# Full GNN layer in raw Bass: pre-norm, two projected node tables, windowed edge aggregation over sorted destinations, and the residual output

A Trainium2 kernel in raw Bass, reviewed for correctness before it was run.

## The reference

~~~python
import numpy as np
import jax
import jax.numpy as jnp
def _softmax(x, axis=-1):
    return jax.nn.softmax(x, axis=axis)
def _gelu(x):
    return jax.nn.gelu(x, approximate=True)
def _silu(x):
    return jax.nn.silu(x)
def _sigmoid(x):
    return jax.nn.sigmoid(x)
def _layernorm(x, axis=-1, eps=1e-05):
    m = jnp.mean(x, axis=axis, keepdims=True)
    v = jnp.var(x, axis=axis, keepdims=True)
    return (x - m) / jnp.sqrt(v + eps)
def _scatter_add(tgt, idx, src, axis=0):
    return tgt.at[idx].add(src)
def _segment_sum(src, seg, n):
    return jax.ops.segment_sum(src, seg, n)
kernel_name = 'mk_gnn_preln_d1_gnn_r8_ac0864'
def setup_inputs(seed: int=0):
    np.random.seed(seed)
    _w = jnp.asarray
    def _rec_inputs():
        import jax
        import jax.numpy as jnp
        _gk = jax.random.key(seed)
        x = -0.0005121 + 1.001 * jax.random.normal(jax.random.fold_in(_gk, 1), (12500, 64), jnp.float32)
        src = jax.random.randint(jax.random.fold_in(_gk, 2), (200000,), 0, 12500, jnp.int32)
        dst = jnp.minimum((12500 * jax.random.uniform(jax.random.fold_in(_gk, 3), (200000,)) ** 2.0).astype(jnp.int32), 99999)
        _o = jnp.argsort(dst, stable=True)
        src = src[_o]
        dst = dst[_o]
        return (x, src, dst)
    x, src, dst = _rec_inputs()
    def _L0_gnn_setup():
        import jax, jax.numpy as jnp
        import numpy as np
        N_NODES = 6250
        N_EDGES = 100000
        D_FEAT = 64
        D_HID = 128
        key = jax.random.key(seed)
        k_hid, k_w1, k_w2, k_src, k_dst = jax.random.split(key, 5)
        hid = jax.random.normal(k_hid, (N_NODES, D_FEAT), dtype=jnp.float32)
        W1 = jax.random.normal(k_w1, (2 * D_FEAT, D_HID), dtype=jnp.float32) * (1.0 / np.sqrt(2 * D_FEAT))
        b1 = jnp.zeros((D_HID,), dtype=jnp.float32)
        W2 = jax.random.normal(k_w2, (D_HID, D_FEAT), dtype=jnp.float32) * (1.0 / np.sqrt(D_HID))
        b2 = jnp.zeros((D_FEAT,), dtype=jnp.float32)
        src_idx = jax.random.randint(k_src, (N_EDGES,), 0, N_NODES, dtype=jnp.int64 if jax.config.jax_enable_x64 else jnp.int32)
        dst_idx = jax.random.randint(k_dst, (N_EDGES,), 0, N_NODES, dtype=jnp.int64 if jax.config.jax_enable_x64 else jnp.int32)
        return {'hid': hid, 'W1': W1, 'b1': b1, 'W2': W2, 'b2': b2, 'src_idx': src_idx, 'dst_idx': dst_idx}
    _L0_gnn_all = _L0_gnn_setup()
    _L0_gnn_in = {k: v for k, v in _L0_gnn_all.items() if k in ('W1', 'b1', 'W2', 'b2')}
    del _L0_gnn_all
    return {'x': x, 'src': src, 'dst': dst, 'L0_gnn_W1': _L0_gnn_in['W1'], 'L0_gnn_b1': _L0_gnn_in['b1'], 'L0_gnn_W2': _L0_gnn_in['W2'], 'L0_gnn_b2': _L0_gnn_in['b2']}
def reference(x, src, dst, L0_gnn_W1, L0_gnn_b1, L0_gnn_W2, L0_gnn_b2):
    import jax
    import jax.numpy as jnp
    def _L0_gnn_ref(hid, W1, b1, W2, b2, src_idx, dst_idx):
        import jax, jax.numpy as jnp
        import numpy as np
        N_NODES = 6250
        N_EDGES = 100000
        D_FEAT = 64
        D_HID = 128
        n_nodes = hid.shape[0]
        e = jnp.concatenate([hid[src_idx], hid[dst_idx]], axis=1)
        m = jax.nn.relu(e @ W1 + b1) @ W2 + b2
        s = jax.ops.segment_sum(m, dst_idx, num_segments=n_nodes)
        cnt = jax.ops.segment_sum(jnp.ones((m.shape[0],), dtype=m.dtype), dst_idx, num_segments=n_nodes)
        return s / jnp.maximum(cnt, 1.0)[:, None]
    h = jnp.maximum(_layernorm(x, axis=-1), 0.0)
    x = x + _L0_gnn_ref(h, L0_gnn_W1, L0_gnn_b1, L0_gnn_W2, L0_gnn_b2, src, dst)
    return x
_drawn_inputs = setup_inputs
def setup_inputs(seed=0):
    import zlib
    import numpy as np
    out = dict(_drawn_inputs(seed))
    spreads = {'L0_gnn_b1': (0.0, 0.1), 'L0_gnn_b2': (0.0, 0.1)}
    factors = {}
    for name, (base, spread) in spreads.items():
        noise = np.random.default_rng([zlib.crc32(name.encode()), seed]).standard_normal(out[name].shape)
        drawn = base * np.exp(spread * noise) if base else spread * noise
        out[name] = jnp.asarray(drawn.astype(out[name].dtype))
    for name, factor in factors.items():
        out[name] = (out[name] * factor).astype(out[name].dtype)
    return out
~~~

## The kernel

A first version; none has passed the check yet.

The kernel projects the normalised features once per node into a source table P and a destination table Q (with b1 added), so that each edge needs only relu(P[src] + Q[dst]). Edges go in quads of 512. P rows are gathered by index, while Q rows come from a 64-row window at the lowest destination of each 256 edges and are spread with a 0/1 matmul. A second 0/1 matmul sums the edges of a window into a hidden-by-node accumulator and a count row in SBUF. W2, b2, the division by the count and the residual are applied once per node at the end, and all five engines are ordered by hand-written semaphores with rings of 6 and 3.

~~~python
from contextlib import ExitStack
import concourse.bass as bass
from concourse import mybir
F32 = mybir.dt.float32
I32 = mybir.dt.int32
ALU = mybir.AluOpType
ACT = mybir.ActivationFunctionType
AX = mybir.AxisListType
NODES, FEAT, HID, EDGES = 12500, 64, 128, 200000
EPS = 1e-5
NP = 125
NT = NODES // NP
GT = 10
GROUPS = NT // GT
SPLIT = 112
WIN = 64
PAIRS = -(-EDGES // 256)
FULL = EDGES // 256
REST = EDGES - FULL * 256
PT = -(-PAIRS // 128)
QUADS = -(-PAIRS // 2)
CHUNKS = -(-EDGES // 128)
RING = 6
MID = 3
PAD = 65535
ACOLS = 12800
BT = 7
BATCHES = -(-NT // BT)
LEAD = 4
def gnn_kernel(nc, x, src, dst, W1, b1, W2, b2, out):
    p_table = nc.dram_tensor("p_table", [NODES, HID], F32).ap()
    q_table = nc.dram_tensor("q_table", [NODES + WIN, HID], F32).ap()
    ctx = ExitStack()
    with ctx:
        def sb(name, shape, dt=F32):
            return ctx.enter_context(nc.sbuf_tensor(name, shape, dt))
        def sem(name):
            return ctx.enter_context(nc.semaphore(name))
        ident = sb("ident", [128, 128])
        columns = sb("columns", [128, WIN])
        part = sb("part", [128, 1])
        ones = sb("ones", [128, 1])
        w1 = sb("w1", [128, 2, 2, HID])
        b1_all = sb("b1_all", [NP, HID])
        w2 = sb("w2", [HID, FEAT + 1])
        b2_one = sb("b2_one", [1, FEAT + 1])
        xs = sb("xs", [NP, NT, FEAT])
        area = sb("area", [128, ACOLS])
        count = area[0:1, :]
        centred = [area[0:NP, k * 640:(k + 1) * 640].rearrange("p (t f) -> p t f", t=GT) for k in (0, 1)]
        squares = [area[0:NP, (2 + k) * 640:(3 + k) * 640].rearrange("p (t f) -> p t f", t=GT) for k in (0, 1)]
        hs = [area[0:NP, (4 + k) * 640:(5 + k) * 640].rearrange("p (t f) -> p t f", t=GT) for k in (0, 1)]
        ht = [area[:, 3840 + k * 640:3840 + k * 640 + 5 * NP].rearrange("p (i n) -> p i n", i=5) for k in (0, 1)]
        p_stage = [area[0:NP, 5120 + k * 1280:6400 + k * 1280].rearrange("p (t h) -> p t h", t=GT) for k in (0, 1)]
        q_stage = [area[0:NP, 7680 + k * 1280:8960 + k * 1280].rearrange("p (t h) -> p t h", t=GT) for k in (0, 1)]
        stats = sb("stats", [NP, 2, 6, GT])
        acc = sb("acc", [128, ACOLS])
        NE = PT * 256
        src_i = acc[:, 0:NE].bitcast(I32).rearrange("p (t e) -> p t e", t=PT)
        dst_i = acc[:, NE:2 * NE].bitcast(I32).rearrange("p (t e) -> p t e", t=PT)
        src_f = acc[:, 2 * NE:3 * NE].rearrange("p (t e) -> p t e", t=PT)
        dst_f = acc[:, 3 * NE:4 * NE].rearrange("p (t e) -> p t e", t=PT)
        low = sb("low", [128, PT])
        base = sb("base", [128, PT * 128])
        base_i = sb("base_i", [1, PT * 128], I32)
        node_of = sb("node_of", [WIN, PT * 128])
        src_e = sb("src_e", [128, PT * 256], I32)
        rel_e = sb("rel_e", [128, PT * 256])
        idx = sb("idx", [128, RING, 4], I32)
        g = sb("g", [128, RING, 4 * HID])
        qw = sb("qw", [WIN, RING, 2, HID])
        dst_b = sb("dst_b", [WIN, RING, 512], I32)
        spread = sb("spread", [WIN, MID, 4, 128])
        member = sb("member", [128, MID, 4, WIN])
        z = sb("z", [128, MID, 4 * HID])
        r = sb("r", [128, MID, 4 * HID])
        recip = sb("recip", [NP, 2, 2, BT])
        zero_rows = z[0:WIN, 0, 0:HID]
        bank = [ctx.enter_context(nc.psum_tensor(f"bank{i}", [128, 512], F32)) for i in range(8)]
        def sems(names):
            return [sem(n) for n in names.split()]
        consts, pads, w1_zero, zeroed, w_in, b1_in, w2_in, src_in, dst_in, q_pad = sems(
            "consts pads w1_zero zeroed w_in b1_in w2_in src_in dst_in q_pad")
        cast_done, low_done, base_psum, base_done, windows, dst_psum, src_psum, dst_table, src_table = sems(
            "cast_done low_done base_psum base_done windows dst_psum src_psum dst_table src_table")
        x_in = [sem(f"x_in{n}") for n in range(GROUPS)]
        sum_done, mean_done, centred_done, sq_done, ss_done, var_done, std_done, rstd_done, h_done = sems(
            "sum_done mean_done centred_done sq_done ss_done var_done std_done rstd_done h_done")
        ht_psum, ht_done, p_psum, p_staged, q_psum, q_staged = sems(
            "ht_psum ht_done p_psum p_staged q_psum q_staged")
        p_out, q_out = [sem("p_out0"), sem("p_out1")], [sem("q_out0"), sem("q_out1")]
        idx_ready, masks, zq_done, z_done, r_done, u_psum, u_step = sems(
            "idx_ready masks zq_done z_done r_done u_psum u_step")
        gathered = [sem(f"gathered{k}") for k in range(RING)]
        window_in = [sem(f"window_in{k}") for k in range(RING)]
        o_psum, most_done, recip_done, res_done = sems("o_psum most_done recip_done res_done")
        out_done = sem("out_done")
        block = ctx.enter_context(nc.Block())
        x_v = x.rearrange("(p t) f -> p t f", t=NT)
        out_v = out.rearrange("(p t) f -> p t f", t=NT)
        p_v = p_table.rearrange("(p t) h -> p t h", t=NT)
        q_v = q_table[0:NODES, :].rearrange("(p t) h -> p t h", t=NT)
        def columns_of(table, t0, tiles):
            return table[:, 256 * t0:256 * (t0 + tiles)].rearrange("e (t p h) -> e t h p", t=tiles, h=2)
        def of_bank(b, tiles):
            return bank[b][:, 0:256 * tiles].rearrange("e (t h p) -> e t h p", t=tiles, h=2)
        def rounds(eng, first, last, size, step):
            whole = (last - first) // size
            with eng.Fori(0, whole) as i:
                for j in range(first, first + size):
                    step(i * size + j, j % size, i + j // size)
            for n in range(first + whole * size, last):
                step(n, n % size, n // size)
        def chunks_of(n):
            return CHUNKS - 4 * n if isinstance(n, int) and n == QUADS - 1 else 4
        def done(n):
            return n + (1 + RING)
        def summed(n):
            return 4 * n + 4 * (1 + RING)
        @block.sync
        def _(sp):
            def load_edges(what, to, loaded):
                at = (PT - 1) * 128 * 256
                rows = FULL - (PT - 1) * 128
                sp.dma_start(to[:, 0:PT - 1, :],
                             what[0:at].rearrange("(t p e) -> p t e", p=128, e=256)).then_inc(loaded, 16)
                sp.dma_start(to[0:rows, PT - 1, :],
                             what[at:at + rows * 256].rearrange("(p e) -> p e", e=256)).then_inc(loaded, 16)
                sp.dma_start(to[rows:rows + 1, PT - 1, 0:REST],
                             what[FULL * 256:EDGES].rearrange("(p e) -> p e", p=1)).then_inc(loaded, 16)
            for n in range(GROUPS):
                s = slice(n * GT, (n + 1) * GT)
                sp.dma_start(xs[0:SPLIT, s, :], x_v[0:SPLIT, s, :]).then_inc(x_in[n], 16)
                sp.dma_start(xs[SPLIT:NP, s, :], x_v[SPLIT:NP, s, :]).then_inc(x_in[n], 16)
                if n == 1:
                    sp.wait_ge(pads, 2)
                    load_edges(dst, dst_i, dst_in)
                    load_edges(src, src_i, src_in)
            def store_tables(n, k, use):
                s = bass.ds(n * GT, GT)
                sp.wait_ge(p_staged, n * 3 + 3)
                sp.dma_start(p_v[0:SPLIT, s, :], p_stage[k][0:SPLIT]).then_inc(p_out[k], 16)
                sp.dma_start(p_v[SPLIT:NP, s, :], p_stage[k][SPLIT:NP]).then_inc(p_out[k], 16)
                sp.wait_ge(q_staged, n * 3 + 3)
                sp.dma_start(q_v[0:SPLIT, s, :], q_stage[k][0:SPLIT]).then_inc(q_out[k], 16)
                sp.dma_start(q_v[SPLIT:NP, s, :], q_stage[k][SPLIT:NP]).then_inc(q_out[k], 16)
            sp.wait_ge(zeroed, 1)
            sp.dma_start(q_table[NODES:NODES + WIN, :], zero_rows[:, :]).then_inc(q_pad, 16)
            rounds(sp, 0, GROUPS, 2, store_tables)
            for k in (0, 1):
                sp.wait_ge(q_out[k], 16 * GROUPS)
            sp.wait_ge(q_pad, 16)
            sp.wait_ge(windows, 2)
            def load_window(n, k, use):
                sp.wait_ge(zq_done, done(n - RING))
                for j in (0, 1):
                    at = sp.value_load(base_i[0:1, bass.ds(n * 2 + j, 1)], min_val=0, max_val=NODES)
                    sp.dma_start(qw[:, k, j, :], q_table[bass.ds(at, WIN), :]).then_inc(window_in[k], 16)
                edges = 512 if chunks_of(n) == 4 else EDGES - n * 512
                sp.dma_start(dst_b[:, k, 0:edges],
                             dst[bass.ds(n * 512, edges)].rearrange("(o e) -> o e", o=1).to_broadcast([WIN, edges]))\
                    .then_inc(window_in[k], 16)
            rounds(sp, 0, QUADS, RING, load_window)
            for b in range(BATCHES):
                s = slice(BT * b, min(BT * (b + 1), NT))
                sp.wait_ge(res_done, NT if b == BATCHES - 1 else BT * (b + 1))
                sp.dma_start(out_v[0:SPLIT, s, :], xs[0:SPLIT, s, :]).then_inc(out_done, 16)
                sp.dma_start(out_v[SPLIT:NP, s, :], xs[SPLIT:NP, s, :]).then_inc(out_done, 16)
            sp.wait_ge(out_done, 32 * BATCHES)
        @block.gpsimd
        def _(pool):
            nc.gpsimd.memset(dst_i[:, PT - 1, :], PAD).then_inc(pads, 1)
            nc.gpsimd.memset(src_i[:, PT - 1, :], 0).then_inc(pads, 1)
            nc.gpsimd.memset(w1[:, :, :, :], 0.0).then_inc(w1_zero, 1)
            nc.gpsimd.memset(ident[:, :], 0.0).then_inc(consts, 1)
            pool.wait_ge(consts, 1)
            nc.gpsimd.affine_select(out=ident[:, :], in_=ident[:, :], compare_op=ALU.not_equal, fill=1.0,
                                    base=0, pattern=[[-1, 128]], channel_multiplier=1).then_inc(consts, 1)
            nc.gpsimd.iota(columns[:, :], pattern=[[1, WIN]], base=0, channel_multiplier=0,
                           allow_small_or_imprecise_dtypes=True).then_inc(consts, 1)
            nc.gpsimd.iota(part[:, :], pattern=[[0, 1]], base=0, channel_multiplier=1,
                           allow_small_or_imprecise_dtypes=True).then_inc(consts, 1)
            nc.gpsimd.memset(ones[:, :], 1.0).then_inc(consts, 1)
            nc.gpsimd.memset(w2[:, FEAT:FEAT + 1], 0.0).then_inc(consts, 1)
            nc.gpsimd.memset(b2_one[:, FEAT:FEAT + 1], 1.0).then_inc(consts, 1)
            nc.gpsimd.memset(zero_rows[:, :], 0.0).then_inc(zeroed, 1)
            pool.wait_ge(dst_in, 48)
            nc.gpsimd.tensor_copy(dst_f, dst_i).then_inc(cast_done, 1)
            pool.wait_ge(src_in, 48)
            nc.gpsimd.tensor_copy(src_f, src_i).then_inc(cast_done, 1)
            pool.wait_ge(cast_done, 2)
            pool.wait_ge(src_table, 4)
            pool.wait_ge(dst_table, 4)
            nc.gpsimd.memset(acc[:, :], 0.0).then_inc(u_step, 4 * RING)
            pool.wait_ge(p_out[1], 16 * GROUPS)
            def gather(n, k, use):
                pool.wait_ge(p_out[0], 16 * GROUPS)
                pool.wait_ge(idx_ready, n + 1)
                pool.wait_ge(z_done, done(n - RING))
                for j in range(chunks_of(n)):
                    nc.gpsimd.indirect_dma_start(
                        out=g[:, k, j * HID:(j + 1) * HID], out_offset=None, in_=p_table,
                        in_offset=bass.IndirectOffsetOnAxis(ap=idx[:, k, j:j + 1], axis=0)).then_inc(gathered[k], 16)
            rounds(pool, 0, QUADS, RING, gather)
        @block.scalar
        def _(act):
            act.wait_ge(w1_zero, 1)
            for half in (0, 1):
                act.dma_start(w1[FEAT * half:FEAT * (half + 1), half, :, :], W1.rearrange("(a f) h -> f a h", a=2)).then_inc(w_in, 16)
            act.dma_start(b1_all[:, :], b1.rearrange("(o h) -> o h", o=1).to_broadcast([NP, HID])).then_inc(b1_in, 16)
            act.dma_start(w2[:, 0:FEAT], W2).then_inc(w2_in, 16)
            act.dma_start(b2_one[:, 0:FEAT], b2.rearrange("(o f) -> o f", o=1)).then_inc(w2_in, 16)
            act.wait_ge(base_psum, 1)
            nc.scalar.copy(base[:, 0:512], bank[2][:, :]).then_inc(base_done, 1)
            nc.scalar.copy(base[:, 512:PT * 128], bank[3][:, 0:PT * 128 - 512]).then_inc(base_done, 1)
            for m in range(4):
                tiles = min(2, PT - 2 * m)
                act.wait_ge(src_psum, m + 1)
                nc.scalar.copy(columns_of(src_e, 2 * m, tiles), of_bank(4 + m, tiles)).then_inc(src_table, 1)
            def std_of(n, k):
                act.wait_ge(centred_done, n + 1)
                nc.scalar.activation(squares[k], centred[k], ACT.Square).then_inc(sq_done, 1)
                act.wait_ge(var_done, n + 1)
                nc.scalar.activation(stats[:, k, 3, :], stats[:, k, 2, :], ACT.Sqrt).then_inc(std_done, 1)
            def ht_of(n, k):
                act.wait_ge(ht_psum, n + 1)
                nc.scalar.copy(ht[k][:, 0:4, :],
                               bank[0][:, 0:4 * NP].rearrange("p (i n) -> p i n", i=4)).then_inc(ht_done, 1)
                nc.scalar.copy(ht[k][:, 4, :], bank[1][:, 0:NP]).then_inc(ht_done, 1)
            def p_of(n, k, use):
                act.wait_ge(p_psum, n + 1)
                act.wait_ge(p_out[k], use * 32)
                for m in range(3):
                    w = min(4, GT - 4 * m)
                    nc.scalar.copy(p_stage[k][:, 4 * m:4 * m + w, :],
                                   bank[2 + m][0:NP, 0:HID * w].rearrange("p (t h) -> p t h", t=w)).then_inc(p_staged, 1)
            rounds(act, 0, GROUPS, 2, lambda n, k, use: (std_of(n, k), ht_of(n, k), p_of(n, k, use)))
            def copy_indices(n, k, use):
                act.wait_ge(gathered[k], use * 64)
                nc.scalar.copy(idx[:, k, :], src_e[:, bass.ds(n * 4, 4)]).then_inc(idx_ready, 1)
            act.sem_inc(r_done, RING)
            for n in range(LEAD):
                copy_indices(n, n, 0)
            def relu(n, k, use):
                w = HID * chunks_of(n)
                act.wait_ge(z_done, done(n))
                act.wait_ge(u_psum, done(n - MID))
                nc.scalar.activation(r[:, k % MID, 0:w], z[:, k % MID, 0:w], ACT.Relu).then_inc(r_done, 1)
            def indices_and_relu(n, k, use):
                if not isinstance(n, int) or n + LEAD < QUADS:
                    copy_indices(n + LEAD, (k + LEAD) % RING, use + (k + LEAD) // RING)
                relu(n, k, use)
            rounds(act, 0, QUADS, RING, indices_and_relu)
        @block.vector
        def _(dve):
            dve.wait_ge(cast_done, 1)
            nc.vector.tensor_reduce(low[:, :], dst_f, AX.X, ALU.min).then_inc(low_done, 1)
            dve.wait_ge(base_done, 2)
            dve.wait_ge(consts, 7)
            nc.vector.tensor_copy(base_i[:, :], base[0:1, :]).then_inc(windows, 1)
            nc.vector.tensor_scalar(node_of[:, :], base[0:WIN, :], part[0:WIN, :], None, ALU.add).then_inc(windows, 1)
            for m in range(4):
                tiles = min(2, PT - 2 * m)
                dve.wait_ge(dst_psum, m + 1)
                w = base[:, 256 * m:256 * m + 128 * tiles].rearrange("e (t o p) -> e t o p", t=tiles, o=1)
                nc.vector.tensor_tensor(columns_of(rel_e, 2 * m, tiles), of_bank(4 + m, tiles),
                                        w.to_broadcast([128, tiles, 2, 128]), ALU.subtract).then_inc(dst_table, 1)
            def centre(n, k, use):
                xg = xs[:, bass.ds(n * GT, GT), :]
                mean = stats[:, k, 1, :]
                nc.vector.tensor_reduce(stats[:, k, 0, :], xg, AX.X, ALU.add).then_inc(sum_done, 1)
                dve.wait_ge(sum_done, n + 1)
                nc.vector.tensor_scalar(mean, stats[:, k, 0, :], 1.0 / FEAT, None, ALU.mult).then_inc(mean_done, 1)
                dve.wait_ge(mean_done, n + 1)
                nc.vector.tensor_tensor(centred[k], xg, mean.unsqueeze(2).to_broadcast([NP, GT, FEAT]),
                                        ALU.subtract).then_inc(centred_done, 1)
            def normalise(n, k, use):
                total, var, std, rstd = (stats[:, k, m, :] for m in (5, 2, 3, 4))
                dve.wait_ge(sq_done, n + 1)
                nc.vector.tensor_reduce(total, squares[k], AX.X, ALU.add).then_inc(ss_done, 1)
                dve.wait_ge(ss_done, n + 1)
                nc.vector.tensor_scalar(var, total, 1.0 / FEAT, EPS, ALU.mult, ALU.add).then_inc(var_done, 1)
                dve.wait_ge(std_done, n + 1)
                nc.vector.reciprocal(rstd, std).then_inc(rstd_done, 1)
                dve.wait_ge(rstd_done, n + 1)
                dve.wait_ge(ht_psum, n - 1 if not isinstance(n, int) or n else 0)
                nc.vector.scalar_tensor_tensor(hs[k], centred[k], 0.0, rstd.unsqueeze(2).to_broadcast([NP, GT, FEAT]),
                                               ALU.max, ALU.mult).then_inc(h_done, 1)
            def q_of(n, k, use):
                dve.wait_ge(q_psum, n + 1)
                dve.wait_ge(q_out[k], use * 32)
                for m in range(3):
                    w = min(4, GT - 4 * m)
                    nc.vector.tensor_tensor(q_stage[k][:, 4 * m:4 * m + w, :],
                                            bank[5 + m][0:NP, 0:HID * w].rearrange("p (t h) -> p t h", t=w),
                                            b1_all[:, :].unsqueeze(1).to_broadcast([NP, w, HID]),
                                            ALU.add).then_inc(q_staged, 1)
            for n in range(GROUPS):
                dve.wait_ge(x_in[n], 32)
            dve.wait_ge(b1_in, 16)
            centre(0, 0, 0)
            centre(1, 1, 0)
            normalise(0, 0, 0)
            def first_stage(n, k, use):
                centre(n + 1, 1 - k, 0)
                normalise(n, k, use)
                q_of(n - 1, 1 - k, use - (1 - k) if isinstance(n, int) else (use if k else use - 1))
            rounds(dve, 1, GROUPS - 1, 2, first_stage)
            normalise(GROUPS - 1, 1, 0)
            q_of(GROUPS - 2, 0, (GROUPS - 2) // 2)
            q_of(GROUPS - 1, 1, (GROUPS - 2) // 2)
            for k in (0, 1):
                dve.wait_ge(p_out[k], 16 * GROUPS)
                dve.wait_ge(q_out[k], 16 * GROUPS)
            nc.vector.memset(count, 0.0).then_inc(z_done, RING)
            def masks_of(n, k, use):
                dve.wait_ge(window_in[k], use * 48 + 48)
                dve.wait_ge(zq_done, done(n - MID))
                dve.wait_ge(u_psum, done(n - MID))
                chunks = chunks_of(n)
                flat = spread[:, k % MID, :, :].rearrange("p c e -> p (c e)")
                for j in (0, 1):
                    s = slice(256 * j, min(256 * (j + 1), 128 * chunks))
                    nc.vector.tensor_scalar(flat[:, s], dst_b[:, k, s], node_of[:, bass.ds(n * 2 + j, 1)], None,
                                            ALU.is_equal)
                for j in range(chunks):
                    last = nc.vector.tensor_scalar(member[:, k % MID, j, :], columns[:, :],
                                                   rel_e[:, bass.ds(n * 4 + j, 1)], None, ALU.is_equal)
                last.then_inc(masks, 1)
            def add_rows(n, k, use):
                w = HID * chunks_of(n)
                dve.wait_ge(zq_done, done(n))
                dve.wait_ge(gathered[k], use * 64 + 16 * chunks_of(n))
                dve.wait_ge(r_done, done(n - MID))
                nc.vector.tensor_tensor(z[:, k % MID, 0:w], bank[k % MID][:, 0:w], g[:, k, 0:w],
                                        ALU.add).then_inc(z_done, 1)
            def add_sums(n, k, use):
                dve.wait_ge(u_psum, done(n))
                at = [dve.value_load(base_i[0:1, bass.ds(n * 2 + j, 1)], min_val=0, max_val=NODES) for j in (0, 1)]
                sums = bank[MID + k % MID]
                for j in (0, 1):
                    u, c = acc[:, bass.ds(at[j], WIN)], count[:, bass.ds(at[j], WIN)]
                    dve.wait_ge(u_step, summed(n - 1) + 2 * j)
                    nc.vector.tensor_tensor(u, u, sums[:, WIN * j:WIN * (j + 1)], ALU.add).then_inc(u_step, 1)
                    nc.vector.tensor_tensor(c, c, sums[0:1, WIN * (2 + j):WIN * (3 + j)], ALU.add).then_inc(u_step, 1)
            def quads(n, k, use):
                masks_of(n, k, use)
                add_rows(n - 1, (k - 1) % RING, use - (0 if k else 1))
                add_sums(n - 2, (k - 2) % RING, use)
            masks_of(0, 0, 0)
            masks_of(1, 1, 0)
            add_rows(0, 0, 0)
            rounds(dve, 2, QUADS, RING, quads)
            add_rows(QUADS - 1, (QUADS - 1) % RING, (QUADS - 1) // RING)
            for n in (QUADS - 2, QUADS - 1):
                add_sums(n, n % RING, 0)
            for b in range(BATCHES):
                w = min(BT, NT - BT * b)
                sums = bank[6 + b % 2][0:NP, 0:w * (FEAT + 1)].rearrange("p (t f) -> p t f", t=w)
                most, inverse = recip[:, b % 2, 0, 0:w], recip[:, b % 2, 1, 0:w]
                dve.wait_ge(o_psum, b + 1)
                nc.vector.tensor_scalar(most, sums[:, :, FEAT], 1.0, None, ALU.max).then_inc(most_done, 1)
                dve.wait_ge(most_done, b + 1)
                nc.vector.reciprocal(inverse, most).then_inc(recip_done, 1)
                dve.wait_ge(recip_done, b + 1)
                for t in range(w):
                    nc.vector.scalar_tensor_tensor(xs[:, BT * b + t, :], sums[:, t, 0:FEAT], inverse[:, t:t + 1],
                                                   xs[:, BT * b + t, :], ALU.mult, ALU.add).then_inc(res_done, 1)
        @block.tensor
        def _(pe):
            def transposed(table, done_sem, free):
                for m in range(4):
                    tiles = min(2, PT - 2 * m)
                    if free:
                        pe.wait_ge(dst_table, m + 1)
                    for t in range(tiles):
                        for h in (0, 1):
                            at = 128 * (2 * t + h)
                            last = nc.tensor.transpose(bank[4 + m][:, at:at + 128],
                                                       table[:, 2 * m + t, 128 * h:128 * (h + 1)], ident[:, :])
                    last.then_inc(done_sem, 1)
            pe.wait_ge(consts, 7)
            pe.wait_ge(low_done, 1)
            for t in range(PT):
                last = nc.tensor.matmul(bank[2 + t // 4][:, 128 * (t % 4):128 * (t % 4 + 1)],
                                        low[:, t:t + 1].to_broadcast([128, 128]), ident[:, :], start=True, stop=True)
            last.then_inc(base_psum, 1)
            transposed(dst_f, dst_psum, False)
            pe.wait_ge(cast_done, 2)
            transposed(src_f, src_psum, True)
            pe.wait_ge(w_in, 32)
            pe.wait_ge(src_table, 4)
            def transpose_h(n, k, use):
                pe.wait_ge(h_done, n + 1)
                pe.wait_ge(ht_done, n * 2)
                for i in range(5):
                    last = nc.tensor.transpose(bank[i // 4][:, NP * (i % 4):NP * (i % 4 + 1)],
                                               hs[k][:, 2 * i:2 * i + 2, :].rearrange("p t f -> p (t f)"),
                                               ident[0:NP, 0:NP])
                last.then_inc(ht_psum, 1)
            def products(n, k, use):
                pe.wait_ge(ht_done, n * 2 + 2)
                for half, staged, psum in ((0, p_staged, p_psum), (1, q_staged, q_psum)):
                    pe.wait_ge(staged, n * 3)
                    for t in range(GT):
                        last = nc.tensor.matmul(bank[2 + 3 * half + t // 4][0:NP, HID * (t % 4):HID * (t % 4 + 1)],
                                                ht[k][:, t // 2, :], w1[:, t % 2, half, :],
                                                start=True, stop=True)
                    last.then_inc(psum, 1)
            rounds(pe, 0, GROUPS, 2, lambda n, k, use: (transpose_h(n, k, use), products(n, k, use)))
            pe.wait_ge(q_staged, 3 * GROUPS)
            pe.wait_ge(p_staged, 3 * GROUPS)
            pe.sem_inc(zq_done, RING)
            pe.sem_inc(u_psum, RING)
            def spread_q(n, k, use):
                pe.wait_ge(masks, n + 1)
                pe.wait_ge(z_done, done(n - MID))
                for j in range(chunks_of(n)):
                    last = nc.tensor.matmul(bank[k % MID][:, HID * j:HID * (j + 1)], spread[:, k % MID, j, :],
                                            qw[:, k, j // 2, :], start=True, stop=True)
                last.then_inc(zq_done, 1)
            def sum_edges(n, k, use):
                pe.wait_ge(r_done, done(n))
                pe.wait_ge(u_step, summed(n - MID))
                sums = bank[MID + k % MID]
                chunks = chunks_of(n)
                for j in (0, 1):
                    pair = range(2 * j, min(2 * j + 2, chunks))
                    for c in pair:
                        nc.tensor.matmul(sums[:, WIN * j:WIN * (j + 1)], r[:, k % MID, HID * c:HID * (c + 1)],
                                         member[:, k % MID, c, :], start=c == pair[0], stop=c == pair[-1])
                    for c in pair:
                        last = nc.tensor.matmul(sums[0:1, WIN * (2 + j):WIN * (3 + j)], ones[:, :],
                                                member[:, k % MID, c, :], start=c == pair[0], stop=c == pair[-1])
                last.then_inc(u_psum, 1)
            spread_q(0, 0, 0)
            rounds(pe, 1, QUADS, RING, lambda n, k, use: (spread_q(n, k, use),
                                                          sum_edges(n - 1, (k - 1) % RING, 0)))
            sum_edges(QUADS - 1, (QUADS - 1) % RING, 0)
            pe.wait_ge(w2_in, 32)
            pe.wait_ge(u_step, summed(QUADS - 1))
            for b in range(BATCHES):
                w = min(BT, NT - BT * b)
                if b >= 2:
                    pe.wait_ge(res_done, BT * (b - 1))
                for t in range(w):
                    node = slice(BT * b + t, BT * b + t + (NP - 1) * NT + 1, NT)
                    o = bank[6 + b % 2][0:NP, (FEAT + 1) * t:(FEAT + 1) * (t + 1)]
                    nc.tensor.matmul(o, acc[:, node], w2[:, :], start=True, stop=False)
                    last = nc.tensor.matmul(o, count[:, node], b2_one[:, :], start=False, stop=True)
                last.then_inc(o_psum, 1)
_INS = ["x", "src", "dst", "L0_gnn_W1", "L0_gnn_b1", "L0_gnn_W2", "L0_gnn_b2"]
def kernel(**inputs):
    import numpy as _np
    import concourse.bacc as _bacc
    from concourse import mybir as _mybir
    from concourse.bass_utils import run_bass_kernel_spmd as _run
    nc = _bacc.Bacc("TRN2", target_bir_lowering=False, num_devices=1)
    arrays, args = {}, []
    for name in _INS:
        a = _np.ascontiguousarray(inputs[name])
        arrays[f"in_{name}_dram"] = a
        args.append(nc.dram_tensor(f"in_{name}_dram", a.shape, _mybir.dt.from_np(a.dtype), kind="ExternalInput").ap())
    out = nc.dram_tensor("out_0_dram", [NODES, FEAT], F32, kind="ExternalOutput").ap()
    gnn_kernel(nc, *args, out)
    r = _run(nc, [arrays], core_ids=[0])
    return r.results[0]["out_0_dram"]
~~~

## The check

The check is the build for the chip, then a run in the instruction-level simulator with its race detector on. The run must end, and the outputs must be finite and agree with the reference within bounds. The ways it can end:

A. it passes
B. a data race: two accesses to the same memory (SBUF, PSUM or DRAM) that nothing orders, a PSUM bank conflict among them
C. a semaphore race: a wait that different increments can meet, or an increment or clear that is not ordered with a wait and can change what the wait sees
D. deadlock or hang: instructions wait on each other for ever, whether the build finds the cycle, the simulator stops, or the run times out
E. NaN or inf turns up in an output or on the way
F. wrong values: finite, but they differ from the reference by more than the check allows
G. a read of memory that was never written or still holds another tile's data, or an access out of bounds
H. the build refuses the kernel: no space, an operand or instruction that the hardware rules do not allow, or a check of the builder such as low-precision accumulation
I. the chip stops the program with an error

## The review, before the run

Constants: PAIRS 782, PT 7, QUADS 391, CHUNKS 1563, 10 groups, 15 batches. The last quad (390) has 320 edges and 3 chunks.

**Space.** The SBUF tensors sum to about 209,900 bytes per partition. The Trainium skill's SBUF page leaves about 208 KiB, so they fit narrowly. Eight PSUM banks and about 72 semaphores are used.

**Edge tables.** `low` times `ident` gives base[m, 128t+p] = low[p, t]. `columns_of` puts pair 128t+p, half h at column 256t+2p+h, which is the chunk number. Padded edges get 65535 minus base, so their `member` rows are zero. 256 edges span about 32 nodes at the sparse end, inside WIN = 64. `at` + 64 is at most 12564, which `q_table` and `acc` both hold.

**Aliases.**
- `acc` holds the index tables first. Pool clears it only after `cast_done` 2, `src_table` 4 and `dst_table` 4, which cover the DVE reduce and the PE transposes.
- `count` is row 0 of `area`. It is cleared after both `p_out` and `q_out` reach 160, and the preceding `q_psum` waits cover the PE reads of `ht`.
- `zero_rows` lies in `z`. Its DMA is closed by `q_pad` before any window load, hence before `add_rows(0)`.

**First stage.** Each p_out[k] and q_out[k] gets 32 per use, 160 in all. `hs` is reused after `ht_psum` n-1, that is, transpose n-2. `ht` is reused after transpose n, which follows products n-2 on PE. Banks 0–1, 2–4 and 5–7 are released by `ht_done`, `p_staged` and `q_staged`. No wait cycle was found.

**Edge loop.** `done(n)` = n+7 matches a seed of 6. `summed(n)` = 4n+28 matches Pool's 24 plus four per quad; the total of 1588 is what PE awaits.
- `qw` and `dst_b`: reused after `zq_done` of n-6, which implies the masks were made.
- `idx`: `gathered[k]` at use*64. `g`: `z_done` of n-6.
- `spread` and `member`: `zq_done` and `u_psum` of n-3.
- `z`: `r_done` of n-3. `r`: `u_psum` of n-3.
- Banks 0–2: `z_done` of n-3. Banks 3–5: `u_step` of n-3.
- Shared DMA semaphores are awaited only at the sum of everything issued.
- DVE reading its own `node_of`, `base_i`, `rel_e` and `count` is ordered through SP or PE.

**Tails.** `rounds(pe, 1, QUADS, RING, ...)` has 390/6 = 65 whole rounds, so quad 390 is a register expression and `chunks_of` returns 4. The extra matmul reads the `spread` chunk left by quad 387 and a loaded `qw`. It writes bank 0 columns 384–511, which `add_rows(390)` does not read (w = 384).

ACT's loop likewise copies indices for 391–393. Columns reach 1575 of 1792, and the waits of 65*64 on slots 1–3 are met by quads 385–387. Columns 320–383 of `dst_b` are stale at quad 390 but written, and belong to padded edges.

**Accumulation.** In `sum_edges` each group closes before the next `start`. The skill's PSUM page says `first_mm` clears bits rather than data, so the finished neighbours survive. In the output, W2 opens the group and the count row adds to the same region.

**Output.** 7*65 = 455 columns fit one bank. `res_done` 7(b-1) frees bank 6 + b%2. `out_done` reaches 480. The count column yields max(cnt, 1), and b2 is multiplied by the count, as in the reference.

**Least trust.** The builder's rules deserve it: a register offset inside a pointer scalar (`node_of[:, bass.ds(n * 2 + j, 1)]`, `rel_e[...]`), and `.then_inc(u_step, 4 * RING)` and `.then_inc(z_done, RING)`. The skill's overview says compute semaphores increment by 1. Nothing shown settles whether larger steps are refused. The sequencer-side `sem_inc` seeds carry no data and precede every engine increment of their semaphores.

A 0.55, B 0.08, C 0.05, D 0.04, E 0.01, F 0.05, G 0.04, H 0.17, I 0.01

Forecast: A.

## The result

The version passed the check.

## Why

The run passed. It is the only run shown and no variant is shown, so each slip below is reasoned and **not run**.

**Two offsets carry the edge loop.** `done(n)` is n + 7. A seed of 6 plus one increment per quad makes each semaphore read exactly that after quad n. `zq_done` and `u_psum` get their seed from `pe.sem_inc`, `r_done` from `act.sem_inc`, and `z_done` from the count memset.

`summed(n)` is 4n + 28: 24 from Pool's clear of `acc`, then four per quad. After 391 quads it is 1588, the value the output stage awaits. A seed one short would leave the first `add_sums`, which needs 24, waiting, and the run would not end.

**The seeds on real writes also order data.** `nc.gpsimd.memset(acc[:, :], 0.0).then_inc(u_step, 4 * RING)` stands behind `cast_done` 2, `src_table` 4 and `dst_table` 4, because the edge tables lie in `acc`. The first `add_sums` needs 24, so it cannot precede the clear. The count memset follows the waits on all of `p_out` and `q_out`. The first sum into `count` depends on `z_done` 7, which needs that memset's 6.

**Overlapping windows.** The two windows of a quad can share nodes. `dve.wait_ge(u_step, summed(n - 1) + 2 * j)` makes the second read-modify-write wait for the first. Without `+ 2 * j` no wait would order the second after the first.

**Shared PSUM banks.** In `sum_edges` the hidden sums and the count share a bank and its first quadrant. Each pair closes before the next `start`. One loop over `c` issuing both matmuls would let the count's `start` clear the bits of the open hidden sum. Its second matmul would then overwrite partitions 0–31.

**DVE rewriting its own buffers.** `centre(n + 1)` rewrites the `centred` half that `normalise(n - 1)` read, and DVE does not wait on `h_done`. DVE issued that read earlier, and `centre` first waits on `sum_done` and `mean_done` of its own later instructions. `hs[k]` is protected from PE by the `ht_psum` wait of n − 1, which covers transpose n − 2.

**Symbolic trips.** `rounds` gives a register expression inside `Fori`, where `chunks_of` always returns 4. DVE's loop covers quads 2–385 and unrolls 386–390, so it sees three chunks at quad 390. PE's `spread_q` has 65 whole rounds and issues four there. The extra matmul reads written memory, and `add_rows` stops at column 384. ACT's spare index copies for 391–393 meet their waits of 4160 exactly: slots 1–3 get 65 quads of 64.

**Values.** A window near the end reaches past row 12499 of `q_table`. The zero rows behind `q_pad` keep 0/1 products finite there, since a zero weight does not cancel NaN. Padded edges use source 0 and destination 65535, so their `member` rows are zero. At the sparse end, with about 8 edges per node, 256 edges span about 32 nodes, within `WIN`. A sparser draw past 64 nodes would lose edges silently.

**Space.** About 209,900 bytes are used. `RING` = 7 would add 5,136 and exceed the roughly 208 KiB the review counts against.

The evidence does not settle which waits are redundant, how much margin the value bounds left, or whether another graph would fit the windows.

## On a chip

The pass leaves open whether the chip applies increments of 6 and 24 from compute instructions (the overview page the review cites speaks of 1) as the simulator does. It also leaves open whether fp32 matmuls and transposes carry node numbers up to 12499 exactly there; the code depends on this, and nothing shown settles it.

## The review in hindsight

The forecast was right. Three steps decided it: matching `done` and `summed` to their seeds, following the memory aliases in `acc`, `area` and `z` to the waits that release them, and seeing that `rounds(pe, 1, QUADS, RING, ...)` treats quad 390 as a full quad and that the extra work is harmless.

Its largest reserve, 0.17 on H, went to register offsets in pointer scalars and to increments above 1. The build and the run accepted both.

Coverage was thin in the first stage. It never mentions `centred`, `squares` or `stats`, although `centre(n + 1)` rewrites a buffer without a wait on `h_done`. "No wait cycle was found" is stated without the trace. "ordered through SP or PE" names no semaphores; for `count` the link is the memset's `z_done` seed. The overlap of the two windows in one quad, ordered by `+ 2 * j`, is also not worked out. The omitted places turn out to be closed by the code.

## What to carry to other kernels

When semaphores are seeded so that a loop needs no special first trips, write the value after trip n as seed plus increments and compare it with every wait, the last trip included. Where a helper behaves differently for a Python integer and a loop register, work out for each engine which trips are unrolled, because engines that start at different trips can disagree about the partial last one. Where several accumulation groups share a PSUM bank and quadrant, check that each closes before the next `start`, which clears the bits of the whole bank on the quadrants it writes.
